# A change to a kernel

A Trainium2 kernel in raw Bass. Each change is traced through the code before it is run; then its result is given, and at the end why.

## The inputs

From the reference program:

~~~python
kernel_name = 'mk_adaln_d1_jaxref_r8_c30d81'
~~~

The reference program's inputs, by name, type and shape:

~~~text
L0_attn_hidden_states: float32 [16, 256, 256]
L0_attn_q_w: float32 [2048, 256]
L0_attn_q_b: float32 [2048]
L0_attn_k_w: float32 [2048, 256]
L0_attn_k_b: float32 [2048]
L0_attn_v_w: float32 [2048, 256]
L0_attn_v_b: float32 [2048]
L0_attn_a_w: float32 [16, 256]
L0_attn_a_b: float32 [16]
L0_attn_b_w: float32 [16, 256]
L0_attn_b_b: float32 [16]
L0_attn_og_w: float32 [2048, 256]
L0_attn_o_w: float32 [256, 2048]
L0_attn_o_b: float32 [256]
L0_ffn_gate_w: float32 [16, 256]
L0_ffn_w13: float32 [16, 352, 256]
L0_ffn_w2: float32 [16, 256, 176]
L0_ffn_sw13: float32 [704, 256]
L0_ffn_sw2: float32 [256, 352]
L0_c: float32 [16, 256]
L0_wmod: float32 [256, 1536]
~~~

## The kernel

This version passes the check below. Parts that the changes do not touch are left out, as marked.

~~~python
import concourse.bass as bass
from concourse import mybir
from contextlib import ExitStack
FP32 = mybir.dt.float32
F32R = mybir.dt.float32r
ALU = mybir.AluOpType
ACT = mybir.ActivationFunctionType
AX = mybir.AxisListType
P = 128
H = 256
KC = H // P
B = 16
L = 256
T = B * L
NT = T // P
ST = 512
TS = ST // P
NS = T // ST
BS = ST // L
NQ = 4
NH = 16
HG = 4
NG = NH // HG
CH = 64
E = 16
TOPK = 6
I = 176
IS = 2 * I
ER = P // E
ME = I // ER
MS = -(-IS // P)
NM = ME + MS
MW = 3 * H
LN_EPS = 1e-5
NORM_EPS2 = (1e-12 * float(P) ** 0.5) ** 2
SA, CA, GA, SB, CB, GB = range(6)
Q, K, V, G, O = range(5)
CHUNKS = ("turn", "beta", "x1", "logits", "wturn", "prep", "tile", "final")
NI = NQ * NG * 2
N = NI * TS
NU = NQ * NM * 2
def after(eng, sem, count):
    if count > 0:
        eng.wait_ge(sem, count)
def f32(ap):
    return ap.bitcast(FP32)
def heads(ap):
    return ap.rearrange("p (h d) -> p h d", d=P)
def supertile(i):
    return 2 * (i // (2 * NG)) + i % 2
def group(i):
    return (i % (2 * NG)) // 2
def plan():
    side = {(n, p): [] for n in range(N) for p in range(2)}
    late = {u: [] for u in range(NU)}
    def put(n, p, *task):
        side[n, p].append(task)
    def first_norm(s, n):
        put(n, 0, "stats", "a", s)
        put(n + 1, 0, "norm", "a", s)
        put(n + 1, 1, "turn", "a", s, 0)
        put(n + 2, 0, "turn", "a", s, 1)
        put(n + 2, 1, "split", "a", s)
        put(n + 2, 1, "beta", s)
        put(n + 3, 0, "soft1", s)
        put(n + 3, 1, "soft2", s)
        put(n + 4, 0, "soft3", s)
    def route(s, put, places):
        for task in (("delta", s), ("x1", s, 0), ("x1", s, 1), ("stats", "f", s), ("norm", "f", s), ("turn", "f", s, 0),
                     ("turn", "f", s, 1), (("split", "f", s), ("logits", s)), ("prob", s), ("pick", s), ("weigh", s),
                     ("wturn", s)):
            at = next(places)
            for part in task if isinstance(task[0], tuple) else (task,):
                put(*at, *part)
    def from_unit(n):
        while True:
            yield n, 0
            if n % TS != 1:
                yield n, 1
            n += 1
    put(0, 0, "soft2", 0)
    put(0, 1, "soft3", 0)
    first_norm(1, 0)
    for q in range(1, NQ):
        for a in range(2):
            route(2 * (q - 1) + a, put, from_unit(32 * q - 1 + 8 * a))
    for q in range(NQ - 1):
        for a in range(2):
            first_norm(2 * (q + 1) + a, 32 * q + 18 + 4 * a)
    free = lambda n, p: (n % TS, p) != (1, 1) and not any(t[0] in CHUNKS for t in side[n, p])
    for g in range(1, NG):
        todo = [(kind, c) for kind in range(5) for c in range(KC)]
        for n in range(8 * (g - 1), 8 * g):
            for p in range(2):
                if todo and free(n, p):
                    put(n, p, "prep", g, *todo.pop(0))
    todo = [(m, part) for m in range(NM) for part in range(2)]
    for n in range(33, N - 8):
        for p in range(2):
            if todo and free(n, p) and not (p and any(t[0] == "tile" for t in side[n, 0])):
                put(n, p, "tile", *todo.pop(0))
    assert not todo
    for a in range(2):
        route(2 * (NQ - 1) + a, lambda u, *task: late[u].append(task), ((u,) for u in range(2 + 28 * a, NU, 2)))
    for q in range(NQ):
        for a in range(2):
            for half in range(2):
                u = 2 * NM * (q + 1) + 1 + 2 * a + half
                if u < NU:
                    late[u].append(("final", q, a, half))
    return side, late
def build(nc, x, q_w, q_b, k_w, k_b, v_w, v_b, b_w, b_b, og_w, o_w, o_b, gate_w, w13, w2, sw13, sw2, c, wmod, out):
    ctx = ExitStack()
    with ctx:
        sb = lambda name, shape, dt=FP32: ctx.enter_context(nc.sbuf_tensor(name, shape, dt))
        bank = lambda name: ctx.enter_context(nc.psum_tensor(name, [P, 512], FP32))
        sem = lambda name: ctx.enter_context(nc.semaphore(name))
        dram = lambda name, shape: nc.dram_tensor(name, shape, FP32, kind="Internal").ap()
# ... lines 119 to 122 left out
        ga_ob = sb("ga_ob", [P, KC, B])
        o_b_sb = sb("o_b_sb", [P, KC])
        b_b_sb = sb("b_b_sb", [P, NH])
        b_wt, gate_wt, silu_t = sb("b_wt", [P, KC, NH]), sb("gate_wt", [P, KC, E]), sb("silu_t", [P, KC, B])
        beta = sb("beta", [P, NT, NH])
        minus_half = sb("minus_half", [P, 2 * HG])
        causal = sb("causal", [P, P])
        w_qkv = sb("w_qkv", [P, 2, 3, KC, 2, 512], F32R)
        w_gate, w_out = sb("w_gate", [P, KC, 2, 512], F32R), sb("w_out", [P, KC, 2, 512], F32R)
        h_t = sb("h_t", [P, 4, KC, 2, ST], F32R)
        bias = sb("bias", [P, 2, 3, HG * P])
        raw = [[sb(f"{n}_sb{b}", [P, HG * P]) for b in range(2)] for n in "qkv"]
        squares = sb("squares", [P, 2, HG * P])
# ... lines 136 to 145 left out
        x_in, xn = sb("x_in", [P, TS, H]), sb("xn", [P, TS, H])
        stats, mean_var = sb("stats", [P, TS, 6]), sb("mean_var", [P, TS, 2])
        var_eps, rstd = sb("var_eps", [P, TS]), sb("rstd", [P, TS])
        h_f = sb("h_f", [P, KC, ST])
        z = sb("z", [P, TS * NH])
        soft = [sb(f"soft{j}", [P, TS * NH]) for j in range(3)]
# ... lines 152 to 154 left out
        prob, picked = prob_ext[:, :, 0:E], sb("picked", [P, TS, E])
# ... lines 156 to 158 left out
        delta = work[:, :].rearrange("p (c n) -> p c n", c=KC)
# ... lines 160 to 209 left out
        z_done, soft_abs, soft_exp, soft_one, soft_ln, soft_step, beta_ready = (
            sem("z_done"), sem("soft_abs"), sem("soft_exp"), sem("soft_one"), sem("soft_ln"), sem("soft_step"),
            sem("beta_ready"))
# ... lines 213 to 227 left out
        hid_hi_done, hid_lo_done, downed = sem("hid_hi_done"), sem("hid_lo_done"), sem("downed")
        y_scaled = [sem(f"y_scaled{c}") for c in range(KC)]
        summed_out = sem("summed_out")
        res_stored = [sem(f"res_stored{r}") for r in range(4)]
        side, late = plan()
        boot = [("stats", "a", 0), ("norm", "a", 0), ("turn", "a", 0, 0), ("turn", "a", 0, 1), ("split", "a", 0),
                ("beta", 0), ("soft1", 0)]
        order = boot + [t for n in range(N) for p in range(2) for t in side[n, p]] + [t for u in range(NU) for t in late[u]]
        order += [("final", NQ - 1, a, half) for a in range(2) for half in range(2)]
        chunk_at = {t: j for j, t in enumerate(t for t in order if t[0] in CHUNKS)}
        second = {t for n in range(N) if n % TS in (3, 0) for t in side[n, 1] if t[0] in CHUNKS}
        bank_at = {t: sum((v in second) == (t in second) for v in list(chunk_at)[:j]) for t, j in chunk_at.items()}
        side_bank = {t: (out_ps, side_freed[1]) if t in second else (misc, side_freed[0]) for t in chunk_at}
        added_by = {t: (n + 1) // TS - 1 for n in range(N) for t in side[n, 1] if t in second}
        second_by = [sum(t in second for v in range(n) for p in range(2) for t in side[v, p]) for n in range(N + 1)]
        norm_at = {t[1:3]: j for j, t in enumerate(t for t in order if t[0] == "norm")}
        staged = []
        for t in order:
            if t[0] in ("prep", "tile"):
                staged.append(t)
            elif t[0] == "split" and t[1] == "f":
                staged += [(*t, h) for h in range(KC)]
        stage_at = {t: j for j, t in enumerate(staged)}
        nat_order = list(dict.fromkeys(t[:-1] for t in order if t[0] in ("prep", "tile")))
        nat_at = {t: j for j, t in enumerate(nat_order)}
        nat_dmas = lambda t: 1 if t[0] == "prep" else 4
        nat_count = {t: 16 * sum(nat_dmas(v) for v in nat_order[j % 2:j + 1:2]) for j, t in enumerate(nat_order)}
        stage_stored_by = lambda j: 16 * (j // 2 + 1)
        last_tile = max(stage_at["tile", m, part] for m in range(NM) for part in range(2))
# ... lines 257 to 259 left out
        def _(sp):
            def load_x(kind, s):
                v = norm_at[kind, s]
                after(sp, xn_done, v)
                before = [t for t in norm_at if norm_at[t] == v - 1]
                if before and before[0][0] == "f":
                    sp.wait_ge(x1_stored, 16 * (before[0][1] + 1))
                sp.dma_start(x_in[:, :, :], x_t[s * TS:(s + 1) * TS].rearrange("t p c -> p t c")).then_inc(x_loaded, 16)
            def natural(kind, g):
                if kind == O:
                    return o_w[:, g * 512:(g + 1) * 512].rearrange("(c p) n -> p c n", p=P)
                return (q_w, k_w, v_w, og_w)[kind][g * 512:(g + 1) * 512, :].rearrange("(h p) n -> p h n", p=P)
# ... lines 272 to 321 left out
            def load_bias(gi):
                after(sp, biased[V], 8 * (gi - 1))
                for j, src in enumerate((q_b, k_b, v_b)):
                    sp.dma_start(bias[:, gi % 2, j, :],
                                 src[(gi % NG) * 512:(gi % NG + 1) * 512].rearrange("(a n) -> a n", a=1)
                                 .partition_broadcast(P).rearrange("p a n -> p (a n)")).then_inc(bias_loaded[gi % 2], 16)
            def store_stage(j, to):
                sp.wait_ge(stage_hi, j + 1)
                sp.wait_ge(stage_lo, j + 1)
                sp.dma_start(*to(f32(stage[j % 2][:, :, :]))).then_inc(stored[j % 2], 16)
# ... lines 332 to 357 left out
            def load_tile(w):
                m = w % NM
                after(sp, downed, 2 * (w - 4) + 2)
                sp.dma_start(f32(tiles_w[:, w % 4]), tile_scr[m]).then_inc(tile_loaded[w % 4], 16)
            def load_quarter(q):
                for a in range(2):
                    s = 2 * q + a
                    for h in range(KC):
                        j = stage_at["split", "f", s, h]
                        sp.wait_ge(stored[j % 2], stage_stored_by(j))
                    sp.wait_ge(comb_stored, 16 * (s + 1))
                    sp.dma_start(f32(h_t[:, s % 4]).rearrange("p c s n -> p c (s n)"),
                                 h2_scr[s].rearrange("c p n -> p c n")).then_inc(h2_loaded[q % 2], 16)
                    sp.dma_start(combine[q % 2][:, a, :], comb_scr[s].unsqueeze(1).broadcast_to([E, ER, ST]))\
                      .then_inc(comb_loaded[q % 2], 16)
            def load_x1(q):
                for a in range(2):
                    s = 2 * q + a
                    sp.wait_ge(x1_stored, 16 * (s + 1))
                    sp.dma_start(f32(x1_sb[:, q % 2, a * TS:(a + 1) * TS, :]), x1_scr[s]).then_inc(x1_loaded[q % 2], 16)
# ... lines 378 to 386 left out
            for kind in range(5):
                sp.dma_start(boot_nat[kind].rearrange("p (h n) -> p h n", h=KC if kind == O else HG), natural(kind, 0))\
                  .then_inc(boot_loaded[kind], 16)
                if kind == V:
                    sp.dma_start(b_b_sb[:, :], b_b.rearrange("(a n) -> a n", a=1).partition_broadcast(P)
                                 .rearrange("p a n -> p (a n)")).then_inc(small_loaded, 16)
                    sp.dma_start(o_b_sb[:, :], o_b.rearrange("(c p) -> p c", p=P),
                                 allow_slow_non_contiguous=True).then_inc(small_loaded, 16)
                    load_bias(0)
            for j in range(2):
# ... lines 397 to 412 left out
            def prefetch(n):
                for t in coming.get(n, ()):
                    if t[0] == "x":
                        load_x(*t[1:])
                    else:
                        load_nat(t)
# ... lines 419 to 423 left out
            def boot_store(kind):
                src = w_qkv[:, 0, kind] if kind < 3 else (w_gate if kind == G else w_out)[:, :, :, :]
                sp.wait_ge(boot_hi, 2 * (kind + 1))
                sp.wait_ge(boot_lo, 2 * (kind + 1))
                sp.dma_start(head_scr[0, kind].rearrange("c p n -> p c n"), f32(src).rearrange("p c s n -> p c (s n)"))\
                  .then_inc(boot_stored, 16)
# ... lines 430 to 492 left out
            for r in range(4):
                sp.wait_ge(res_stored[r], 16 * NQ)
        @block.gpsimd
        def _(pool):
            pool.memset(ident, 0.0)
            pool.memset(minus_half[:, :], -0.5)
            pool.memset(causal[:, :], 1.0)
            pool.memset(prob_ext[:, :, E:E + 2], 2.0).then_inc(made, 1)
            pool.wait_ge(made, 1)
            pool.affine_select(out=ident, in_=ident, compare_op=ALU.not_equal, fill=1.0, base=0,
                               pattern=[[-1, P]], channel_multiplier=1)
            pool.affine_select(out=causal[:, :], in_=causal[:, :], compare_op=ALU.is_ge, fill=0.0, base=0,
                               pattern=[[1, P]], channel_multiplier=-1).then_inc(made, 1)
            pool.wait_ge(made, 2)
            pool.memset(causal[0:CH, CH:P], 0.0).then_inc(made, 1)
            pool.wait_ge(made, 3)
            def do(task):
                if task[0] == "stats":
                    v = norm_at[task[1:3]]
                    pool.wait_ge(eps_added, v + 1)
                    after(pool, xn_done, v)
                    pool.tensor_tensor(rstd[:, :], var_eps[:, :], minus_half[:, 0:TS], ALU.pow).then_inc(rstd_done, 1)
                elif task[0] == "tile" and task[1] == NM - 3 and task[2] == 0:
                    u = nat_at["tile", NM - 1]
                    pool.wait_ge(nat_turned, u - 1)
                    pool.memset(nat[u % 2][:, :], 0.0).then_inc(nat_padded, 1)
            for task in boot:
                do(task)
            for n in range(N):
                i, t = divmod(n, TS)
                b, s, g = t % 2, supertile(i), group(i)
                pool.wait_ge(guard_done, n + 1)
                after(pool, q_scaled, n - 1)
                after(pool, scale_done, n - 1)
                pool.tensor_tensor(inv_norm[b][:, :], guarded[b][:, :], minus_half[:, :], ALU.pow).then_inc(inverted, 1)
                pool.wait_ge(inverted, n + 1)
                q = heads(raw[Q][b][:, :])
                pool.tensor_tensor(q, q, inv_norm[b][:, 0:HG].unsqueeze(2).broadcast_to([P, HG, P]), ALU.mult)\
                    .then_inc(q_scaled, 1)
                after(pool, v_scaled, n - 1)
                pool.wait_ge(beta_ready, s + 1)
                pool.tensor_tensor(v_scale[b][:, :], inv_norm[b][:, HG:2 * HG],
                                   beta[:, s * TS + t, g * HG:(g + 1) * HG], ALU.mult).then_inc(scale_done, 1)
                pool.wait_ge(scale_done, n + 1)
                pool.wait_ge(biased[V], n + 1)
                v = heads(raw[V][b][:, :])
                pool.tensor_tensor(v, v, v_scale[b][:, :].unsqueeze(2).broadcast_to([P, HG, P]), ALU.mult)\
                    .then_inc(v_scaled, 1)
                for p in range(2):
                    for task in side[n, p]:
                        do(task)
            for u in range(NU):
                for task in late[u]:
                    do(task)
        @block.tensor
        def _(pe):
            pe.wait_ge(made, 3)
            ORDER = [(w, t) for t in range(2) for w in (Q, K, V)] + [("gate", h) for h in range(HG)] + \
                    [(w, t) for t in range(2, TS) for w in (Q, K, V)]
            def bank_free(i, what, t):
                at = ORDER.index((what, t)) - 2
                before, u = ORDER[at]
                j = i if at >= 0 else i - 1
                if before == "gate":
                    after(pe, gate_ready, HG * j + u + 1)
                else:
                    after(pe, biased[before], TS * j + u + 1)
                return proj_ps[ORDER.index((what, t)) % 2]
            def split_product(out, products):
                n = 3 * len(products)
                for j, ((w_hi, w_lo), (x_hi, x_lo)) in enumerate(products):
                    for m, (w, y) in enumerate(((w_hi, x_hi), (w_lo, x_hi), (w_hi, x_lo))):
                        mm = pe.matmul(out, w, y, start=(j == 0 and m == 0), stop=(3 * j + m == n - 1))
                return mm
            def chunk(task):
                after(pe, side_bank[task][1], bank_at[task])
                if task in second:
                    after(pe, added, 2 * added_by[task])
                return side_bank[task][0]
            def do(task):
                kind = task[0]
                if kind == "turn":
# ... lines 575 to 651 left out
            def mod_product(j, ps, pieces):
                pe.wait_ge(wmod_loaded[j], 32 * (1 + j))
                n = 4 * len(pieces)
                for w in range(n):
                    for h in range(KC):
                        mm = pe.matmul(ps[:, w * B:(w + 1) * B], pieces[w // 4][h][:, (w % 4) * P:(w % 4 + 1) * P],
                                       silu_t[:, h, :], start=(h == 0), stop=(h == KC - 1))
                mm.then_inc(mod_ready, 1)
# ... lines 660 to 662 left out
            def boot_chunk(kind, h):
                j = 2 * kind + h
                after(pe, boot_lo, boot_before[j])
                pe.wait_ge(boot_loaded[kind], 16)
                for r in range(HG):
                    at = h * 512 + r * P if kind == O else r * H + h * P
                    mm = pe.transpose(boot_ps[j][:, r * P:(r + 1) * P], boot_nat[kind][:, at:at + P], ident)
                mm.then_inc(boot_turned, 1)
# ... lines 671 to 696 left out
            def project_gate(i, h):
                gi, s = i // 2, supertile(i)
                if h == 0 and i % 2 == 0:
                    if gi == 0:
                        pe.wait_ge(boot_lo, 8)
                    else:
                        pe.wait_ge(w_loaded[G], 16 * gi)
                ps = bank_free(i, "gate", h)
                split_product(ps[:, :], [([w_gate[:, k, r, h * P:(h + 1) * P] for r in range(2)],
                                          [h_t[:, s % 4, k, r, :] for r in range(2)]) for k in range(KC)])\
                    .then_inc(gate_projected, 1)
            def project_out(i, k):
# ... lines 709 to 719 left out
                split_product(out_ps[:, :], [([w_out[:, k, r, h * P:(h + 1) * P] for r in range(2)],
                                              [gated_hi[:, h, :], gated_lo[:, h, :]]) for h in range(HG)])\
                    .then_inc(out_projected, 1)
            def turn(n):
                b = (n - 1) % 2
                pe.wait_ge(q_scaled, n)
# ... lines 726 to 736 left out
            def score(n):
                pe.wait_ge(qt_copied, n)
                pe.wait_ge(kt_copied, n)
                after(pe, masked, n - 1)
                if n == 1:
                    pe.wait_ge(gained, 3)
                for h in range(HG):
                    at = slice(h * P, (h + 1) * P)
                    mm = pe.matmul(s_ps[:, at], k_t[:, at], q_t[:, at], start=True, stop=True)
                mm.then_inc(scored, 1)
            def attend(n):
                pe.wait_ge(masked, n)
                pe.wait_ge(v_scaled, n)
                after(pe, gated_done, n - 1)
                if n == 1:
                    pe.wait_ge(boot_lo, 10)
                for h in range(HG):
                    at = slice(h * P, (h + 1) * P)
                    mm = pe.matmul(av_ps[:, at], raw[V][(n - 1) % 2][:, at], scores[:, at], start=True, stop=True)
                mm.then_inc(attended, 1)
# ... lines 757 to 836 left out
            up(1, 1)
            for u in range(2, NU):
                if u > 2:
                    up(u, 0)
                up(u, 1)
                down(u - 1)
                for task in late[u]:
                    do(task)
            down(NU - 1)
            for a in range(2):
                for half in range(2):
                    do(("final", NQ - 1, a, half))
        @block.scalar
        def _(act):
            def do(task):
                kind = task[0]
                misc, freed = side_bank.get(task, (None, None))
                if kind == "turn":
                    which, s, h = task[1:]
                    v = norm_at[which, s]
                    act.wait_ge(side_filled, chunk_at[task] + 1)
                    if h == 0:
                        before = [t for t in norm_at if norm_at[t] == v - 1]
                        if before and before[0][0] == "a":
                            after(act, h_ready, before[0][1] + 1)
                            after(act, z_done, before[0][1] + 1)
                        elif before:
                            act.wait_ge(comb_stored, 16 * (before[0][1] + 1))
# ... lines 865 to 873 left out
                    act.nop().then_inc(freed, 1)
                elif kind == "split":
                    which, s = task[1:]
                    if which == "a":
                        for h in range(KC):
                            m = act.activation(h_t[:, s % 4, h, 0, :], h_f[:, h, :], ACT.Copy)
                        m.then_inc(h_hi_done, 1)
                    else:
                        for h in range(KC):
                            j = stage_at[(*task, h)]
                            after(act, stored[j % 2], 16 * (j // 2))
                            act.activation(stage[j % 2][:, 0, :], h_f[:, h, :], ACT.Copy).then_inc(stage_hi, 1)
                elif kind == "soft1":
                    act.wait_ge(soft_abs, task[1] + 1)
                    act.activation(soft[1][:, :], soft[0][:, :], ACT.Exp).then_inc(soft_exp, 1)
                elif kind == "soft2":
                    act.wait_ge(soft_one, task[1] + 1)
                    act.activation(soft[2][:, :], soft[0][:, :], ACT.Ln).then_inc(soft_ln, 1)
                elif kind == "delta":
                    s = task[1]
                    q, a = divmod(s, 2)
                    act.wait_ge(added, 2 * (8 * q + 6 + a + 1))
                    if s:
                        act.wait_ge(side_filled, chunk_at["x1", s - 1, 1] + 1)
                    for h in range(KC):
                        for j in range(BS):
                            at = s * BS + j
                            m = act.activation(delta[:, h, j * L:(j + 1) * L],
                                               acc[:, h, a * ST + j * L:a * ST + (j + 1) * L], ACT.Identity,
                                               bias=ga_ob[:, h, at:at + 1], scale=mod[:, GA * KC + h, at:at + 1])
                    m.then_inc(delta_done, 1)
                elif kind == "prob":
                    act.wait_ge(shifted, task[1] + 1)
                    act.activation(prob, prob, ACT.Exp).then_inc(exp_done, 1)
                elif kind == "wturn":
                    act.wait_ge(side_filled, chunk_at[task] + 1)
                    act.activation(weights_t, misc[0:E, :], ACT.Copy).then_inc(weights_copied, 1)
                    act.wait_ge(weights_copied, task[1] + 1)
                    act.nop().then_inc(freed, 1)
                elif kind == "prep" or kind == "tile":
                    j = stage_at[task]
                    n = 256 if kind == "tile" and task[2] == 1 else 512
# ... lines 916 to 919 left out
            act.wait_ge(narrow_loaded, 48)
            act.activation(q_t[0:B, 0:H], narrow[:, 0:H], ACT.Silu).then_inc(c_ready, 1)
            def boot_part(kind, h):
                j = 2 * kind + h
                to = w_qkv[:, 0, kind, h, 0, :] if kind < 3 else (w_gate if kind == G else w_out)[:, h, 0, :]
                act.wait_ge(boot_turned, j + 1)
                act.activation(to, boot_ps[j][:, :], ACT.Copy).then_inc(boot_hi, 1)
            boot_part(Q, 0)
            boot_part(Q, 1)
            do(("turn", "a", 0, 0))
            boot_part(K, 0)
            do(("turn", "a", 0, 1))
            do(("split", "a", 0))
            boot_part(K, 1)
            boot_part(V, 0)
            boot_part(V, 1)
            do(("soft1", 0))
            def copy_turned(n):
                act.wait_ge(q_turned, n)
                after(act, scored, n - 1)
                act.activation(q_t[:, :], qt_ps[:, :], ACT.Copy).then_inc(qt_copied, 1)
                act.wait_ge(k_turned, n)
                act.activation(k_t[:, :], kt_ps[:, :], ACT.Copy).then_inc(kt_copied, 1)
            def square(n, what):
                act.wait_ge(biased[what], n + 1)
                after(act, guard_done, n - 1)
                for h in range(HG):
                    at = slice(h * P, (h + 1) * P)
                    m = act.activation(squares[:, what, at], raw[what][n % 2][:, at], ACT.Square,
                                       accum_out=sumsq[n % 2][:, what * HG + h:what * HG + h + 1])
                m.then_inc((q_squared, k_squared)[what], 1)
            def hi_part(n):
                i, t = divmod(n - 1, TS)
                act.wait_ge(gated_done, n)
                after(act, out_projected, 2 * i)
                act.activation(gated_hi[:, :, t * P:(t + 1) * P], gated[t % 2][:, :, :], ACT.Copy)\
                   .then_inc(gated_hi_done, 1)
            def silu_gate(i, h):
                act.wait_ge(gate_projected, HG * i + h + 1)
                after(act, gated_done, TS * i)
                act.activation(gate[:, h, :], proj_ps[h % 2][:, :], ACT.Silu).then_inc(gate_ready, 1)
            def scale_y(q, a):
                act.wait_ge(downed, 2 * (q * NM + NM - 1) + a + 1)
                after(act, side_filled, chunk_at["final", q - 1, a, 1] + 1 if q else 0)
                for j in range(BS):
                    at = (2 * q + a) * BS + j
                    m = act.activation(acc[:, 0, a * ST + j * L:a * ST + (j + 1) * L], y_ps[a][0][:, j * L:(j + 1) * L],
                                       ACT.Copy, scale=mod[:, GB * KC, at:at + 1])
                m.then_inc(y_scaled[0], 1)
            def silu(u):
                act.wait_ge(g_done, u + 1)
                after(act, hid_done, u - 1)
                act.activation(silu_g[u % 2][:, :], g_ps[:, :], ACT.Silu).then_inc(silu_done, 1)
            def hi_hidden(u):
                act.wait_ge(hid_done, u + 1)
                after(act, downed, u - 1)
                act.activation(hid_hi[u % 2], hid[u % 2], ACT.Copy).then_inc(hid_hi_done, 1)
# ... lines 977 to 1014 left out
        def _(dve):
            def do(task):
# ... lines 1017 to 1034 left out
                elif kind == "norm":
# ... lines 1036 to 1039 left out
                    if before:
                        dve.wait_ge(side_filled, chunk_at[("turn", *before[0], 1)] + 1)
                    for t in range(TS):
                        m = dve.tensor_scalar(xn[:, t, :], x_in[:, t, :], mean_var[:, t, 0:1], rstd[:, t:t + 1],
                                              ALU.subtract, ALU.mult)
                    m.then_inc(xn_done, 1)
                elif kind == "split":
# ... lines 1047 to 1053 left out
                    else:
                        for h in range(KC):
                            j = stage_at[(*task, h)]
                            dve.wait_ge(stage_hi, j + 1)
                            dve.tensor_tensor(stage[j % 2][:, 1, :], h_f[:, h, :], f32(stage[j % 2][:, 0, :]),
                                              ALU.subtract).then_inc(stage_lo, 1)
                elif kind == "beta":
                    s = task[1]
                    dve.wait_ge(side_filled, chunk_at[task] + 1)
                    after(dve, beta_ready, s)
                    if s == 0:
                        dve.wait_ge(small_loaded, 32)
                    dve.tensor_tensor(z[:, :].rearrange("p (t h) -> p t h", h=NH),
                                      misc[:, 0:TS * NH].rearrange("p (t h) -> p t h", h=NH),
                                      b_b_sb[:, :].unsqueeze(1).broadcast_to([P, TS, NH]), ALU.add).then_inc(z_done, 1)
                    dve.wait_ge(z_done, s + 1)
                    dve.nop().then_inc(freed, 1)
                elif kind == "soft1":
                    s = task[1]
                    dve.wait_ge(z_done, s + 1)
                    dve.scalar_tensor_tensor(out=soft[0][:, :], in0=z[:, :], scalar=-1.0, in1=z[:, :], op0=ALU.mult,
                                             op1=ALU.min).then_inc(soft_abs, 1)
                elif kind == "soft2":
                    s = task[1]
                    dve.wait_ge(soft_exp, s + 1)
                    dve.tensor_scalar(soft[0][:, :], soft[1][:, :], 1.0, None, ALU.add).then_inc(soft_one, 1)
                elif kind == "soft3":
                    s = task[1]
                    dve.wait_ge(soft_ln, s + 1)
                    dve.scalar_tensor_tensor(out=soft[1][:, :], in0=soft[0][:, :], scalar=-1.0, in1=soft[1][:, :],
                                             op0=ALU.add, op1=ALU.subtract).then_inc(soft_step, 1)
                    dve.wait_ge(soft_step, 4 * s + 1)
                    dve.reciprocal(soft[0][:, :], soft[0][:, :]).then_inc(soft_step, 1)
                    dve.wait_ge(soft_step, 4 * s + 2)
                    dve.tensor_tensor(soft[1][:, :], soft[1][:, :], soft[0][:, :], ALU.mult).then_inc(soft_step, 1)
                    dve.wait_ge(soft_step, 4 * s + 3)
                    dve.tensor_tensor(soft[2][:, :], soft[2][:, :], soft[1][:, :], ALU.subtract).then_inc(soft_step, 1)
                    dve.wait_ge(soft_step, 4 * s + 4)
                    dve.scalar_tensor_tensor(out=beta[:, s * TS:(s + 1) * TS, :].rearrange("p t h -> p (t h)"),
                                             in0=z[:, :], scalar=0.0, in1=soft[2][:, :], op0=ALU.max,
                                             op1=ALU.add).then_inc(beta_ready, 1)
                elif kind == "x1":
                    s, half = task[1:]
                    dve.wait_ge(side_filled, chunk_at[task] + 1)
# ... lines 1098 to 1102 left out
                    dve.nop().then_inc(freed, 1)
                elif kind == "logits":
                    s = task[1]
                    logits = misc[:, 0:TS * E].rearrange("p (t e) -> p t e", e=E)
                    dve.wait_ge(side_filled, chunk_at[task] + 1)
                    dve.tensor_reduce(top[:, :], logits, AX.X, ALU.max).then_inc(topped, 1)
                    dve.wait_ge(topped, s + 1)
                    dve.tensor_tensor(prob, logits, top[:, :].unsqueeze(2).broadcast_to([P, TS, E]),
                                      ALU.subtract).then_inc(shifted, 1)
                    dve.wait_ge(shifted, s + 1)
                    dve.nop().then_inc(freed, 1)
                elif kind in ("prob", "pick", "weigh"):
                    s = task[1]
                    step = 9 * s
                    by_expert = total[:, :].unsqueeze(2).broadcast_to([P, TS, E])
                    if kind == "prob":
                        dve.wait_ge(exp_done, s + 1)
                        dve.tensor_reduce(total[:, :], prob, AX.X, ALU.add).then_inc(route_step, 1)
                        dve.wait_ge(route_step, step + 1)
                        dve.reciprocal(total[:, :], total[:, :]).then_inc(route_step, 1)
                        dve.wait_ge(route_step, step + 2)
                        dve.tensor_tensor(prob, prob, by_expert, ALU.mult).then_inc(route_step, 1)
                    elif kind == "pick":
                        dve.wait_ge(route_step, step + 3)
                        for t in range(TS):
                            m = dve.max(out=largest[:, t, :], in_=prob_ext[:, t, :])
                        m.then_inc(route_step, 1)
                        dve.wait_ge(route_step, step + 4)
                        for t in range(TS):
# ... lines 1132 to 1134 left out
                        dve.wait_ge(route_step, step + 5)
                        after(dve, side_filled, chunk_at["wturn", s - 1] + 1 if s else 0)
                        dve.scalar_tensor_tensor(out=picked[:, :, :], in0=rest[:, :, 0:E], scalar=0.0, in1=prob,
                                                 op0=ALU.is_lt, op1=ALU.mult).then_inc(route_step, 1)
                    else:
# ... lines 1140 to 1171 left out
            dve.tensor_copy(gate_wt[:, :, :].rearrange("p c b -> p (c b)"), proj_ps[0][:, 2 * n:3 * n]).then_inc(t_copied, 1)
            do(("stats", "a", 0))
            dve.wait_ge(mod_ready, 1)
            dve.tensor_copy(mod[:, 0:4, :].rearrange("p w b -> p (w b)"), proj_ps[1][:, 0:4 * B]).then_inc(gained, 1)
            dve.wait_ge(gained, 1)
            gain = mod[:, CA * KC:(CA + 1) * KC, :]
            dve.tensor_scalar(gain, gain, 1.0, None, ALU.add).then_inc(gained, 1)
            do(("norm", "a", 0))
            def boot_part(kind, h):
                j = 2 * kind + h
                to = w_qkv[:, 0, kind, h] if kind < 3 else (w_gate if kind == G else w_out)[:, h]
                dve.wait_ge(boot_hi, j + 1)
                dve.tensor_tensor(to[:, 1, :], boot_ps[j][:, :], f32(to[:, 0, :]), ALU.subtract).then_inc(boot_lo, 1)
            boot_part(Q, 0)
            boot_part(Q, 1)
            boot_part(K, 0)
            do(("split", "a", 0))
            boot_part(K, 1)
            boot_part(V, 0)
            boot_part(V, 1)
            do(("beta", 0))
            do(("soft1", 0))
            def late_modulation():
                dve.wait_ge(mod_ready, 2)
                dve.tensor_copy(mod[:, 4:12, :].rearrange("p w b -> p (w b)"), s_ps[:, 0:8 * B]).then_inc(gained, 1)
                dve.wait_ge(made, 3)
                dve.wait_ge(gained, 3)
                gain = mod[:, CB * KC:(CB + 1) * KC, :]
                dve.tensor_scalar(gain, gain, 1.0, None, ALU.add).then_inc(gained, 1)
                steps = 4
                for w in (GA, GB):
                    m, s = mod[:, w * KC:(w + 1) * KC, :], sign[:, :, :]
                    dve.wait_ge(gained, steps)
                    dve.tensor_scalar(s, m, 0.0, 2.0, ALU.is_ge, ALU.mult).then_inc(gained, 1)
                    dve.wait_ge(gained, steps + 1)
                    dve.scalar_tensor_tensor(out=m, in0=m, scalar=-1.0, in1=m, op0=ALU.mult, op1=ALU.max).then_inc(gained, 1)
                    dve.wait_ge(gained, steps + 2)
                    dve.tensor_scalar(m, m, 0.25, None, ALU.max).then_inc(gained, 1)
                    dve.wait_ge(gained, steps + 3)
                    dve.scalar_tensor_tensor(out=m, in0=s, scalar=-1.0, in1=m, op0=ALU.add, op1=ALU.mult).then_inc(gained, 1)
                    steps += 4
                dve.wait_ge(gained, steps)
                for h in range(KC):
                    dve.tensor_scalar(ga_ob[:, h, :], mod[:, GA * KC + h, :], o_b_sb[:, h:h + 1], None, ALU.mult)\
                       .then_inc(gained, 1)
            def add_bias(n, what):
                i, t = divmod(n, TS)
                if what == Q and n % 8 == 0:
                    dve.wait_ge(bias_loaded[(n // 8) % 2], 48 * (n // 16 + 1))
                dve.wait_ge(projected[what], n + 1)
                after(dve, (q_turned, k_turned, attended)[what], n - 1)
                at = (t + what) % 2
                dve.tensor_tensor(raw[what][t % 2][:, :], proj_ps[at][:, :], bias[:, (i // 2) % 2, what, :], ALU.add)\
                   .then_inc(biased[what], 1)
            def mask(n):
                dve.wait_ge(scored, n)
                after(dve, attended, n - 1)
                dve.tensor_tensor(heads(scores[:, :]), heads(s_ps[:, :]),
                                  causal[:, :].unsqueeze(1).broadcast_to([P, HG, P]), ALU.mult).then_inc(masked, 1)
            def sum_squares(n):
                dve.wait_ge(q_squared, n + 1)
                dve.wait_ge(k_squared, n + 1)
                after(dve, inverted, n - 1)
                dve.tensor_scalar(guarded[n % 2][:, :], sumsq[n % 2][:, :], NORM_EPS2, None, ALU.max).then_inc(guard_done, 1)
            def apply_gate(n):
                i, t = divmod(n - 1, TS)
                dve.wait_ge(attended, n)
                dve.wait_ge(gate_ready, HG * (i + 1))
                after(dve, gated_hi_done, n - 2)
                after(dve, gated_lo_done, n - 2)
                dve.tensor_tensor(gated[t % 2][:, :, :], heads(av_ps[:, :]), gate[:, :, t * P:(t + 1) * P], ALU.mult)\
                   .then_inc(gated_done, 1)
            def lo_part(n):
                i, t = divmod(n - 1, TS)
                at = slice(t * P, (t + 1) * P)
                dve.wait_ge(gated_hi_done, n)
                after(dve, out_projected, 2 * i)
                dve.tensor_tensor(gated_lo[:, :, at], gated[t % 2][:, :, :], f32(gated_hi[:, :, at]), ALU.subtract)\
                   .then_inc(gated_lo_done, 1)
            def add_out(i, h):
                g, a = group(i), i % 2
                dve.wait_ge(out_projected, 2 * i + h + 1)
                sums = acc[:, h, a * ST:(a + 1) * ST]
                if g == 0:
                    after(dve, delta_done, supertile(i) - 1)
                    dve.tensor_copy(sums, out_ps[:, :]).then_inc(added, 1)
                else:
                    dve.wait_ge(added, 2 * (i - 2) + h + 1)
                    dve.tensor_tensor(sums, out_ps[:, :], sums, ALU.add).then_inc(added, 1)
            def scale_y(q, a):
                dve.wait_ge(downed, 2 * (q * NM + NM - 1) + a + 1)
                after(dve, side_filled, chunk_at["final", q - 1, a, 1] + 1 if q else 0)
                for j in range(BS):
                    at = (2 * q + a) * BS + j
                    m = dve.tensor_scalar(acc[:, 1, a * ST + j * L:a * ST + (j + 1) * L],
                                          y_ps[a][1][:, j * L:(j + 1) * L], mod[:, GB * KC + 1, at:at + 1], None, ALU.mult)
                m.then_inc(y_scaled[1], 1)
            def weigh(u):
                w, a = divmod(u, 2)
                q, m = divmod(w, NM)
                dve.wait_ge(silu_done, u + 1)
                if m < ME:
                    if m == 0 and a == 0:
                        dve.wait_ge(comb_loaded[q % 2], 32 * (q // 2 + 1))
                    dve.tensor_tensor(silu_g[a][:, :], silu_g[a][:, :], combine[q % 2][:, a, :], ALU.mult)\
                       .then_inc(weighted, 1)
            def multiply(u):
                w, a = divmod(u, 2)
                q, m = divmod(w, NM)
                if m < ME:
                    dve.wait_ge(weighted, 2 * (q * ME + m) + a + 1)
                dve.wait_ge(u_done, u + 1)
                after(dve, hid_hi_done, u - 1)
                after(dve, hid_lo_done, u - 1)
                dve.tensor_tensor(hid[a], u_ps[u % 2][:, :], silu_g[a][:, :], ALU.mult).then_inc(hid_done, 1)
            def lo_hidden(u):
                a = u % 2
                dve.wait_ge(hid_hi_done, u + 1)
                after(dve, downed, u - 1)
                dve.tensor_tensor(hid_lo[a], hid[a], f32(hid_hi[a]), ALU.subtract).then_inc(hid_lo_done, 1)
# ... lines 1292 to 1346 left out
_INS = ['L0_attn_hidden_states', 'L0_attn_q_w', 'L0_attn_q_b', 'L0_attn_k_w', 'L0_attn_k_b', 'L0_attn_v_w',
        'L0_attn_v_b', 'L0_attn_b_w', 'L0_attn_b_b', 'L0_attn_og_w', 'L0_attn_o_w', 'L0_attn_o_b',
        'L0_ffn_gate_w', 'L0_ffn_w13', 'L0_ffn_w2', 'L0_ffn_sw13', 'L0_ffn_sw2', 'L0_c', 'L0_wmod']
def kernel(**inputs):
# ... lines 1351 to 1356 left out
    for name in _INS:
        a = _np.ascontiguousarray(inputs[name])
        arrays[f"in_{name}_dram"] = a
        args.append(nc.dram_tensor(f"in_{name}_dram", a.shape, _mybir.dt.from_np(a.dtype), kind="ExternalInput").ap())
    out = nc.dram_tensor("out_dram", (B, L, H), _mybir.dt.float32, kind="ExternalOutput").ap()
# ... lines 1362 to 1365 left out
~~~

## The check

Each version is built for the chip and then run in the instruction-level simulator with its race detector on. The run must end, and the outputs must be finite and agree with the reference within bounds. A version can fail by a data race, a semaphore race, a deadlock, NaN or inf, wrong values, a read of memory that it has not written, or a refusal by the build. The simulator fills memory that was never written with NaN and refuses most reads of bytes that still belong to an earlier tile.

## Change 1, to the kernel above

~~~diff
--- before.py
+++ after.py
@@ -55,45 +55,38 @@
     late = {u: [] for u in range(NU)}
     def put(n, p, *task):
         side[n, p].append(task)
-    def first_norm(s, n):
-        put(n, 0, "stats", "a", s)
-        put(n + 1, 0, "norm", "a", s)
-        put(n + 1, 1, "turn", "a", s, 0)
-        put(n + 2, 0, "turn", "a", s, 1)
-        put(n + 2, 1, "split", "a", s)
-        put(n + 2, 1, "beta", s)
-        put(n + 3, 0, "soft1", s)
-        put(n + 3, 1, "soft2", s)
-        put(n + 4, 0, "soft3", s)
-    def route(s, put, places):
-        for task in (("delta", s), ("x1", s, 0), ("x1", s, 1), ("stats", "f", s), ("norm", "f", s), ("turn", "f", s, 0),
-                     ("turn", "f", s, 1), (("split", "f", s), ("logits", s)), ("prob", s), ("pick", s), ("weigh", s),
-                     ("wturn", s)):
-            at = next(places)
-            for part in task if isinstance(task[0], tuple) else (task,):
-                put(*at, *part)
-    def from_unit(n):
-        while True:
-            yield n, 0
-            if n % TS != 1:
-                yield n, 1
-            n += 1
-    put(0, 0, "soft2", 0)
-    put(0, 1, "soft3", 0)
-    first_norm(1, 0)
+    def first_norm(s, *places):
+        for at, task in zip(places, (("stats", "a", s), ("norm", "a", s), ("turn", "a", s, 0), ("turn", "a", s, 1),
+                                     ("split", "a", s), ("beta", s), ("exp", s), ("one", s), ("log", s), ("soft", s))):
+            put(*at, *task)
+    ROUTE = (("delta",), ("x1", 0), ("x1", 1), ("stats",), ("norm",), ("turn", 0), ("turn", 1), ("split",), ("logits",),
+             ("prob",), ("pick",), ("weigh",), ("wturn",))
+    def route_task(s, kind, *part):
+        return (kind, "f", s, *part) if kind in ("stats", "norm", "turn", "split") else (kind, s, *part)
+    put(0, 0, "one", 0)
+    put(0, 1, "log", 0)
+    put(1, 0, "soft", 0)
+    first_norm(1, (0, 0), (0, 1), (1, 0), (2, 0), (2, 1), (2, 1), (3, 0), (3, 0), (3, 1), (4, 0))
     for q in range(1, NQ):
         for a in range(2):
-            route(2 * (q - 1) + a, put, from_unit(32 * q - 1 + 8 * a))
+            n = 32 * q - 1 + 8 * a
+            for (u, p), task in zip(((0, 0), (0, 1), (1, 0), (1, 1), (2, 0), (3, 0), (3, 1), (4, 0), (4, 1), (5, 0), (6, 0),
+                                     (7, 0), (8, 0)), ROUTE):
+                put(n + u, p, *route_task(2 * (q - 1) + a, *task))
     for q in range(NQ - 1):
         for a in range(2):
-            first_norm(2 * (q + 1) + a, 32 * q + 18 + 4 * a)
+            n = 32 * q + 18 + 4 * a
+            first_norm(2 * (q + 1) + a, *((n + u, p) for u, p in ((0, 0), (1, 0), (1, 1), (2, 0), (2, 1), (2, 1), (4, 0),
+                                                                  (4, 1), (5, 0), (5, 1))))
     free = lambda n, p: (n % TS, p) != (1, 1) and not any(t[0] in CHUNKS for t in side[n, p])
     for g in range(1, NG):
         todo = [(kind, c) for kind in range(5) for c in range(KC)]
-        for n in range(8 * (g - 1), 8 * g):
+        for n in range(max(8 * (g - 1), 2), 8 * g + 2):
             for p in range(2):
                 if todo and free(n, p):
+                    assert n < 8 * g or todo[0][0] == O
                     put(n, p, "prep", g, *todo.pop(0))
+        assert not todo
     todo = [(m, part) for m in range(NM) for part in range(2)]
     for n in range(33, N - 8):
         for p in range(2):
@@ -101,7 +94,8 @@
                 put(n, p, "tile", *todo.pop(0))
     assert not todo
     for a in range(2):
-        route(2 * (NQ - 1) + a, lambda u, *task: late[u].append(task), ((u,) for u in range(2 + 28 * a, NU, 2)))
+        for r, task in enumerate(ROUTE):
+            late[2 + 28 * a + 2 * r].append(route_task(2 * (NQ - 1) + a, *task))
     for q in range(NQ):
         for a in range(2):
             for half in range(2):
@@ -126,6 +120,7 @@
         b_wt, gate_wt, silu_t = sb("b_wt", [P, KC, NH]), sb("gate_wt", [P, KC, E]), sb("silu_t", [P, KC, B])
         beta = sb("beta", [P, NT, NH])
         minus_half = sb("minus_half", [P, 2 * HG])
+        primed = sb("primed", [P, 1])
         causal = sb("causal", [P, P])
         w_qkv = sb("w_qkv", [P, 2, 3, KC, 2, 512], F32R)
         w_gate, w_out = sb("w_gate", [P, KC, 2, 512], F32R), sb("w_out", [P, KC, 2, 512], F32R)
@@ -231,7 +226,7 @@
         res_stored = [sem(f"res_stored{r}") for r in range(4)]
         side, late = plan()
         boot = [("stats", "a", 0), ("norm", "a", 0), ("turn", "a", 0, 0), ("turn", "a", 0, 1), ("split", "a", 0),
-                ("beta", 0), ("soft1", 0)]
+                ("beta", 0), ("exp", 0)]
         order = boot + [t for n in range(N) for p in range(2) for t in side[n, p]] + [t for u in range(NU) for t in late[u]]
         order += [("final", NQ - 1, a, half) for a in range(2) for half in range(2)]
         chunk_at = {t: j for j, t in enumerate(t for t in order if t[0] in CHUNKS)}
@@ -848,6 +843,8 @@
                     do(("final", NQ - 1, a, half))
         @block.scalar
         def _(act):
+            def prime_silu():
+                act.activation(primed[:, :], minus_half[:, 0:1], ACT.Silu)
             def do(task):
                 kind = task[0]
                 misc, freed = side_bank.get(task, (None, None))
@@ -883,12 +880,13 @@
                             j = stage_at[(*task, h)]
                             after(act, stored[j % 2], 16 * (j // 2))
                             act.activation(stage[j % 2][:, 0, :], h_f[:, h, :], ACT.Copy).then_inc(stage_hi, 1)
-                elif kind == "soft1":
+                elif kind == "exp":
                     act.wait_ge(soft_abs, task[1] + 1)
                     act.activation(soft[1][:, :], soft[0][:, :], ACT.Exp).then_inc(soft_exp, 1)
-                elif kind == "soft2":
+                elif kind == "log":
                     act.wait_ge(soft_one, task[1] + 1)
                     act.activation(soft[2][:, :], soft[0][:, :], ACT.Ln).then_inc(soft_ln, 1)
+                    prime_silu()
                 elif kind == "delta":
                     s = task[1]
                     q, a = divmod(s, 2)
@@ -905,6 +903,7 @@
                 elif kind == "prob":
                     act.wait_ge(shifted, task[1] + 1)
                     act.activation(prob, prob, ACT.Exp).then_inc(exp_done, 1)
+                    prime_silu()
                 elif kind == "wturn":
                     act.wait_ge(side_filled, chunk_at[task] + 1)
                     act.activation(weights_t, misc[0:E, :], ACT.Copy).then_inc(weights_copied, 1)
@@ -933,7 +932,7 @@
             boot_part(K, 1)
             boot_part(V, 0)
             boot_part(V, 1)
-            do(("soft1", 0))
+            do(("exp", 0))
             def copy_turned(n):
                 act.wait_ge(q_turned, n)
                 after(act, scored, n - 1)
@@ -1068,16 +1067,14 @@
                                       b_b_sb[:, :].unsqueeze(1).broadcast_to([P, TS, NH]), ALU.add).then_inc(z_done, 1)
                     dve.wait_ge(z_done, s + 1)
                     dve.nop().then_inc(freed, 1)
-                elif kind == "soft1":
-                    s = task[1]
-                    dve.wait_ge(z_done, s + 1)
+                    after(dve, soft_step, 4 * s)
                     dve.scalar_tensor_tensor(out=soft[0][:, :], in0=z[:, :], scalar=-1.0, in1=z[:, :], op0=ALU.mult,
                                              op1=ALU.min).then_inc(soft_abs, 1)
-                elif kind == "soft2":
+                elif kind == "one":
                     s = task[1]
                     dve.wait_ge(soft_exp, s + 1)
                     dve.tensor_scalar(soft[0][:, :], soft[1][:, :], 1.0, None, ALU.add).then_inc(soft_one, 1)
-                elif kind == "soft3":
+                elif kind == "soft":
                     s = task[1]
                     dve.wait_ge(soft_ln, s + 1)
                     dve.scalar_tensor_tensor(out=soft[1][:, :], in0=soft[0][:, :], scalar=-1.0, in1=soft[1][:, :],
@@ -1111,18 +1108,17 @@
                                       ALU.subtract).then_inc(shifted, 1)
                     dve.wait_ge(shifted, s + 1)
                     dve.nop().then_inc(freed, 1)
-                elif kind in ("prob", "pick", "weigh"):
+                elif kind in ("pick", "weigh"):
                     s = task[1]
                     step = 9 * s
                     by_expert = total[:, :].unsqueeze(2).broadcast_to([P, TS, E])
-                    if kind == "prob":
+                    if kind == "pick":
                         dve.wait_ge(exp_done, s + 1)
                         dve.tensor_reduce(total[:, :], prob, AX.X, ALU.add).then_inc(route_step, 1)
                         dve.wait_ge(route_step, step + 1)
                         dve.reciprocal(total[:, :], total[:, :]).then_inc(route_step, 1)
                         dve.wait_ge(route_step, step + 2)
                         dve.tensor_tensor(prob, prob, by_expert, ALU.mult).then_inc(route_step, 1)
-                    elif kind == "pick":
                         dve.wait_ge(route_step, step + 3)
                         for t in range(TS):
                             m = dve.max(out=largest[:, t, :], in_=prob_ext[:, t, :])
@@ -1190,7 +1186,7 @@
             boot_part(V, 0)
             boot_part(V, 1)
             do(("beta", 0))
-            do(("soft1", 0))
+            do(("exp", 0))
             def late_modulation():
                 dve.wait_ge(mod_ready, 2)
                 dve.tensor_copy(mod[:, 4:12, :].rearrange("p w b -> p (w b)"), s_ps[:, 0:8 * B]).then_inc(gained, 1)
~~~

### Trace

1. Hunks, in order.
- `plan()`: `first_norm` takes explicit places and splits the softplus into `exp`, `one`, `log`, `soft`. `route` becomes the `ROUTE` table. Boot tasks for supertile 0 move: `one` (0,0), `log` (0,1), `soft` (1,0). Supertile 1: `stats` (0,0), `norm` (0,1), `turn` (1,0) and (2,0), `split` and `beta` (2,1), `exp` and `one` (3,0), `log` (3,1), `soft` (4,0).
- `prep` ranges shift, with two asserts; late routing is indexed directly.
- New SBUF buffer `primed` [128,1], 4 bytes per partition.
- `boot` ends in `("exp", 0)`.
- ScalarE: `prime_silu()` after the Ln and after the router Exp; kinds renamed.
- VectorE: the `soft_abs` instruction joins `beta` behind `after(dve, soft_step, 4 * s)`; the `prob` arithmetic joins `pick`; the boot call is renamed.

2. Do the build asserts hold? NI = 4*4*2 = 32, N = 128, ME = 22, MS = 3, NM = 25, NU = 200. For g = 1 the range is n = 2..9. Chunks occupy (2,0) and (2,1), and (5,1) is barred. Free places are (3,0), (3,1), (4,0), (4,1), (5,0), (6,0), (6,1), (7,0), (7,1), which is nine; the tenth task lands at (8,0). There n is not below 8, but the tenth task is kind O, so the assert holds. For g = 2, (8,0) is taken, and (8,1), (9,0), (10,0), (10,1), (11,0), (11,1), (12,0), (12,1), (13,0), (14,0) take ten. For g = 3, the turns sit at (19,1), (20,0), (23,1), (24,0) and betas at (20,1), (24,1). Ten places are (16,0), (16,1), (17,0), (18,0), (18,1), (19,0), (21,0), (22,0), (22,1), (23,0). All asserts pass. The 50 tile tasks have 87 units from 33 to 119, with few chunk places, so they fit. The last late index of the routing is 2+28+24 = 54, below 200.

3. `primed`: is the operand legal, and who wrote its input? `minus_half[:, 0:1]` is fp32 in SBUF, and its input comes from `pool.memset(minus_half[:, :], -0.5)`, followed by `made`. The first prime follows `act.wait_ge(soft_one, 1)`. That comes from VectorE after `soft_exp`, then `soft_abs`, then `side_filled`, whose PE producer starts with `pe.wait_ge(made, 3)`. The input is thus written first. `primed` is never read and is written by ScalarE alone, and between two primes ScalarE waits for work that follows its own later increments. Its neighbours, the Ln and the router Exp, carry their own increments, and nothing waits on the prime.

4. `soft_abs` in `beta`: which waits went with the removed block? Only `dve.wait_ge(z_done, s + 1)`, and the same wait still stands before the `nop` just above. For s = 1 the new wait is `soft_step >= 4`. One `soft` task gives four increments: the subtract with `op0=ALU.add`, the reciprocal, the multiply and the subtraction into `soft[2]`. So supertile 0's uses of `soft[0]` and `soft[1]` are finished before the new write. The Ln's next write of `soft[2]` is behind `after(dve, beta_ready, s)` in `beta`. On VectorE, `soft` 0 at (1,0) precedes `beta` 1 at (2,1), so this wait alone forms no cycle. For s = 2, n = 18, `soft` is at (23,1), before `beta` 3 at (24,1).

5. `prob` merged into `pick`: the nine `route_step` increments keep their order, and `exp_done` is still waited for first. `prob` now has only its ScalarE half, at an earlier place than `pick`. That is consistent.

6. `norm` and `soft` have been rearranged around units 0 and 1. Does any producer now stand behind its consumer? GpSimd in unit n = 0 (i = 0, s = 0) runs, before its side tasks:
`pool.wait_ge(beta_ready, s + 1)`, that is `beta_ready >= 1`.
Only afterwards does it reach `for p in range(2): for task in side[n, p]: do(task)`. `side[0, 0]` holds `("stats", "a", 1)`, whose pool part is
`pool.tensor_tensor(rstd[:, :], var_eps[:, :], minus_half[:, 0:TS], ALU.pow).then_inc(rstd_done, 1)`.
So the rstd of supertile 1 cannot exist until `beta_ready` reaches 1.

7. Who raises `beta_ready` to 1? Only the last VectorE instruction of `soft` for s = 0: `.then_inc(beta_ready, 1)`. That task is now `put(1, 0, "soft", 0)`. Of the softplus tasks for supertile 0 the boot list holds only `beta` and `exp`, so no earlier increment exists.

8. What does VectorE meet before (1,0)? At (0,0): `one` for s = 0, which waits for the boot Exp, and the `stats` of supertile 1. At (0,1): `norm` of supertile 1, reading `rstd[:, t:t + 1]` as a scalar operand. The first lines of that branch, 1036 to 1039, are left out. The norm consumes the rstd that GpSimd writes in the task of step 6, and `rstd_done` is the semaphore attached to that write. A correct norm with index v must wait for count v+1, here 2. Boot supplies only count 1.

9. Following it: VectorE at (0,1) waits for `rstd_done` 2. GpSimd in unit 0 waits for `beta_ready` 1, ahead of its stats. The increment that frees it stands later on VectorE's own queue, at (1,0). VectorE cannot pass its wait, so the two hold each other for ever.

10. Could the earlier schedule have had the same cycle, so that this reading is wrong? There `soft3` of supertile 0 was at (0,1), and `norm` of supertile 1 at (1,0). VectorE therefore raised `beta_ready` before waiting for rstd, GpSimd passed unit 0, ran its stats and released the norm. The change swaps exactly these two: norm moves one place earlier and the softplus end one place later. The old order was acyclic and the new one is not.

11. Is there an escape by `log` or ScalarE? `log` 0 at (0,1) lets ScalarE produce `soft_ln`, but VectorE reads it only in `soft`. GpSimd has no other path round its wait. If the hidden norm lines had no rstd wait, the read would be unordered instead; the semaphore exists for this hand-over, so the wait is the well-supported reading.

12. Remaining places: later supertiles have slack, as `beta_ready` 3 for unit 32 comes from `soft` at (23,1). The late route tasks keep their order among themselves. No other fault shows in the printed lines.

13. Weighing: the build completes, and `primed` and the merged tasks are sound. The cycle between VectorE's norm at (0,1) and GpSimd's beta wait in unit 0 is met at the start of the main loop on every schedule. The forecast is a hang there; the remaining doubt is the left-out lines of the norm and of VectorE's unit loop.

Verdict before the run: it deadlocks (chance of passing: 5 in 100).

### Result

The version deadlocked.

~~~text
DeadlockException: Deadlock detected!
simulate(): machine quiescent with 38 timeline(s) still parked — deadlock:
  core 0 I-1158: parked on SemWait { wait: SyncWait { sync_type: semaphore, id: 168, ant_name: Some("beta_ready"), wait_mode: sem_ge_imm, wait_value: Some(1), wait_reg: None }, receive_overhead_ns: 35 }
  core 0 I-16634: parked on SemWait { wait: SyncWait { sync_type: semaphore, id: 179, ant_name: Some("side_filled"), wait_mode: sem_ge_imm, wait_value: Some(4), wait_reg: None }, receive_overhead_ns: 4 }
  core 0 I-21456: parked on SemWait { wait: SyncWait { sync_type: semaphore, id: 157, ant_name: Some("rstd_done"), wait_mode: sem_ge_imm, wait_value: Some(2), wait_reg: None }, receive_overhead_ns: 11 }
  core 0 I-2849: parked on SemWait { wait: SyncWait { sync_type: semaphore, id: 158, ant_name: Some("xn_done"), wait_mode: sem_ge_imm, wait_value: Some(2), wait_reg: None }, receive_overhead_ns: 29 }
[cut]
~~~

## Trying a fix

Step 9 found it: I-1158 is likely GpSimd's `beta_ready` 1 wait in unit 0, and I-21456 VectorE's `rstd_done` 2 wait in the norm at (0,1). `side_filled` 4 and `xn_done` 2 wait downstream. Restoring both swapped places keeps every new task split.

~~~diff
--- before.py
+++ after.py
@@ -65,7 +65,7 @@
         return (kind, "f", s, *part) if kind in ("stats", "norm", "turn", "split") else (kind, s, *part)
     put(0, 0, "one", 0)
-    put(0, 1, "log", 0)
-    put(1, 0, "soft", 0)
-    first_norm(1, (0, 0), (0, 1), (1, 0), (2, 0), (2, 1), (2, 1), (3, 0), (3, 0), (3, 1), (4, 0))
+    put(0, 0, "log", 0)
+    put(0, 1, "soft", 0)
+    first_norm(1, (0, 0), (1, 0), (1, 1), (2, 0), (2, 1), (2, 1), (3, 0), (3, 0), (3, 1), (4, 0))
     for q in range(1, NQ):
         for a in range(2):
~~~

VectorE now raises `beta_ready` at (0,1), before the norm at (1,0) waits for `rstd_done` 2, so GpSimd can leave unit 0 and run its stats. The Ln returns to (0,0) and the first turn to (1,1), both places of the passing schedule. Chunk order and the prep places stay unchanged. The risk left is a second fault in the moved prep, router or merged `beta` tasks, which the early hang would have hidden behind left-out waits. Chance of passing: 83 in 100.

The patched version deadlocked.

~~~text
DeadlockException: Deadlock detected!
simulate(): machine quiescent with 5 timeline(s) still parked — deadlock:
  Core 0: SP waits for ACT, ACT waits for PE, PE waits for SP.
  Core 0: SP is stuck at I-164 (EventSemaphore, just before kernel.py:326): stage_hi (Sem186) is 12 and must be >= 13. ACT I-16893 (Activation, kernel.py:917) would add 1, but comes 9 instructions after I-16880, where ACT is stuck; 83 more instructions would add to it.
  Core 0: ACT is stuck at I-16880 (EventSemaphore, just before kernel.py:959): gate_projected (Sem132) is 8 and must be >= 9. PE I-3487 (Matmult, kernel.py:560) would add 1, but comes 6 instructions after I-3481, where PE is stuck; 119 more instructions would add to it.
[cut]
~~~

### A second try, on top of the first

The first fault is gone; one that it hid shows. ACT waits for `gate_projected` 9, the first gate of i = 2. The printed wait for PE there that SP must supply is `w_loaded[G]` 16, since gi = 1. SP waits for `stage_hi` 13, stage index 12. The line `range(max(8 * (g - 1), 2), 8 * g + 2)` starts group 1 at (3,0), so its tenth prep takes (8,0), and indices 10 to 12 land at (8,1), (9,0), (10,0). Before the change index 12 was at (9,0). ACT now meets it behind the gates; where SP issues the gate load is left out. Index 12 can return to (9,0). Starting at unit 0 restores all thirty printed prep places; only the lower bound changes.

~~~diff
--- before.py
+++ after.py
@@ -82,5 +82,5 @@
     for g in range(1, NG):
         todo = [(kind, c) for kind in range(5) for c in range(KC)]
-        for n in range(max(8 * (g - 1), 2), 8 * g + 2):
+        for n in range(8 * (g - 1), 8 * g + 2):
             for p in range(2):
                 if todo and free(n, p):
~~~

Group 1 takes (0,0), (0,1), (1,0), (3,0) to (6,1), so group 2 starts at (8,0) and index 12 precedes the gates of i = 2, as in the passing version. Both asserts hold, and no buffer grows. The prep order and places then match that version. The tile and router placement from unit 31 on is still untested, where the logits and `wturn` have moved and left-out waits of SP could close another cycle. Chance of passing: 77 in 100.

The patched version passed the check.

The run confirms that restored prep places clear the second deadlock; the patched version was not run on a chip. The message shows SP waiting for the stage of index 12. Where SP issues the gate load is in left-out lines. The runs show that the schedule with index 12 at (10,0) deadlocks and that the one with it at (9,0) passes, not that the place of index 12 decides it. The patch cures both cycles but gives up the early norm and the prep-free units 0 and 1. The bound `8 * g + 2` is now idle, since the groups end at (6,1), (13,0) and (23,0), each below unit `8 * g`. Starting at unit 1 would also put index 12 at (9,0); it was not run.

## Why change 1 failed

The deciding rule comes from the code: each engine runs its stream in order, and a wait blocks what follows on that engine. The original kernel had the same GpSimd order, but `soft3` at (0,1) stood before `norm` at (1,0).

The message on the second fault shows SP, ACT and PE waiting for one another. Before the change, group 1 ended at (6,1) and group 2 started at (8,0). Where SP issues the gate load is left out, so why PE lacks it is not shown.

Both repairs cure the fault rather than silence the check. A chip would hang too: the Trainium skill's page on hangs names unsatisfiable semaphore waits as a cause.

The trace in hindsight. The forecast of a hang was right, by the real cause. Steps 6 to 9 decided it, and step 10 rightly explains why the earlier placement had no such cycle. The figures of step 2 hold when recounted.

Step 8 inferred the norm's wait from left-out lines; the message's `rstd_done` with value 2 supports it.

The trace named no second fault. Step 2 tested the new prep places only against the asserts and listed (8,0) for the tenth task of group 1, but did not ask what the shift does on SP. Step 12 then found no other fault in the printed lines.

To carry over. When tasks are moved between slots of a shared schedule, list for each engine which waits of the main unit precede its side tasks, and check that no task awaits a result whose producer is blocked until a later slot of the waiter's own queue. Do this in the first unit and also wherever a moved list pushes later tasks back: an assert on slots does not prove the order against the other engines.
